# A change to a kernel

A Trainium2 kernel in raw Bass. Each change is traced through the code before it is run; then its result is given, and at the end why.

## The inputs

From the reference program:

~~~python
kernel_name = 'mk_decoder_preln_d1_seqx_r8_4b6805'
~~~

The reference program's inputs, by name, type and shape:

~~~text
x: float32 [4, 512, 128]
ctx_1024: float32 [4, 77, 128]
mask_Bx1x1xS2_bk0: bool [4, 1, 1, 77]
L0_attn_Wq: float32 [128, 128]
L0_attn_bq: float32 [128]
L0_attn_Wk: float32 [128, 128]
L0_attn_bk: float32 [128]
L0_attn_Wv: float32 [128, 128]
L0_attn_bv: float32 [128]
L0_attn_Wp: float32 [128, 128]
L0_attn_bp: float32 [128]
L0_xattn_Wq: float32 [128, 128]
L0_xattn_Wk: float32 [128, 128]
L0_xattn_Wv: float32 [128, 128]
L0_xattn_Wo: float32 [128, 128]
L0_ffn_gate_W: float32 [128, 8]
L0_ffn_gate_b: float32 [8]
L0_ffn_expert_W: float32 [8, 128, 128]
L0_ffn_expert_b: float32 [8, 128]
~~~

## The kernel

This version passes the check below. Parts that the changes do not touch are left out, as marked.

~~~python
from contextlib import ExitStack
import numpy as np
import concourse.bass as bass
from concourse import mybir
F32 = mybir.dt.float32
BF16 = mybir.dt.bfloat16
U8 = mybir.dt.uint8
ALU = mybir.AluOpType
ACT = mybir.ActivationFunctionType
X_AXIS = mybir.AxisListType.X
B, S, D, H, E = 4, 512, 128, 16, 8
DH = D // H
S2 = 77
T = S // 128
PAIRS = H // 2
GROUPS = H // 4
SCALE = float(1.0 / np.sqrt(np.float32(DH)))
MASKED = -(2.0 ** 30)
FUTURE = -3.0e38
FLOOR, LEAST_WEIGHT, TOP_K = 1e-4, 0.1, 2
LN_EPS = 1e-5
VW = DH + 1
STEP, SLOT = 8, 64
MASK_ROW, MAX_ROW, ROWS = 6, 62, 64
Q_PARTS = (0, 0, 0, 1, 1, 2)
K_PARTS = (0, 1, 2, 0, 1, 0)
STACK_DMAS = len(Q_PARTS)
TILE = 32
TILED_PEAKS = ((0, 0),)
PEAKS = [(0, (0, 1, 2, 3))] + [(1, (p, p + 1)) for p in (0, 2)] + [(t, (p,)) for t in (2, 3) for p in range(4)]
TILE_PEAKS = (((0, 0), (1, 128)), ((2, 0),), ((3, 0),))
XPEAKS = [(n, min(n + 6, T * PAIRS)) for n in range(0, T * PAIRS, 6)]
SCORES = ([[(0, j, 0)] for j in range(4)]
          + [[(0, j, 3), (128, j, 1)] for j in range(4)]
          + [[(0, j, 2), (256, j + 2, 2)] for j in (0, 1)])
PROB_PLACE = {(kt, j): (u, col) for u, unit in enumerate(SCORES) for col, j, kt in unit}
VALUES = [((0,), 1), ((1, 3), 3), ((2,), 4)]
SCORE_PAIRS = len(SCORES) // 2
XPROBS = 6
BANKS, CAUSAL_BANKS = 8, (6, 7)
SUMMED_BY_DVE = ((B - 1, 1), (B - 1, 3))
BOTH = "peak", "xpeak", "scores", "xscores"
ACT_COPY, DVE_COPY, POOL_PASS = ("act", 0.48, 0.17), ("dve", 0.61, 0.13), ("pool", 1.15, 0.1)
COSTS = {
# ... lines 45 to 49 left out
    "split_q": (0, (ACT_COPY, POOL_PASS)), "split_k": (0, (ACT_COPY, POOL_PASS)), "split_xq": (0, (ACT_COPY, POOL_PASS)),
    "split_peaks": (0, (("dve", 0.85, 0.1),)), "turn_peaks": (0.22, (("act", 0.5, 0.1), ("act", 1.25, 1.2))),
    "split_xpeaks": (0, (("dve", 0.85, 0.1),)), "turn_xpeaks": (0.22, (("act", 0.5, 0.1), ("act", 1.25, 1.2))),
    "take_mix": (0, (ACT_COPY,)), "mix": (0.43, (("dve", 0.62, 0.1),)),
    "turn_mix": (0.43, (ACT_COPY,)), "add_attention": (0.87, (("dve", 0.75, 0.13),)),
    "xvalues": (0.86, (ACT_COPY,)), "xmix": (0.43, (("dve", 0.62, 0.1),)),
    "gate": (0.25, (("dve", 0.75, 0.1), ("act", 0.25, 0.1))), "choose": (0, (("dve", 4.6, 0.1),)),
    "turn_gate": (0.07, (("act", 0.22, 0.1),)), "expert_bias": (0.25, (DVE_COPY,)), "expert": (0.86, (DVE_COPY,)),
    "sum_experts": (0, (("pool", 2.9, 0.1),)),
# ... lines 59 to 61 left out
LATENCY, HOP, SWITCH, ISSUE, LAND = 0.22, 0.05, 0.0, 0.645, 1.9
WINDOW, BUSY, COLD, FILLER, FILL = 3.413, 1.34, 0.5, 0.216, 0.7
DRAIN, FORCE, CHILL = 0.09, 0, 0
BIAS = ((0.0,) * 4,) * 8
AHEAD = {'peak': 4, 'tile_peak': 3, 'xpeak': 2, 'scores': 2, 'xscores': 5, 'expert': 5}
ORDER = ('scores', 'experts', 'cross', 'scale', 'peaks', 'prepare', 'attend', 'context')
def cost(step):
    kind, b, k = step
    if kind == "peak":
        t, heads = PEAKS[k[1]]
        n = len(heads)
        return n * (t + 3) * 128 / 2400, (("dve", 0.1 + 2 * n * (t + 1) * 128 / 960, 0.1),)
    if kind == "tile_peak":
        return (1.9, 1.3, 1.4)[k[1]], (("dve", (0.56, 0.47, 0.61)[k[1]], 0.1),)
    if kind == "xpeak":
        n = XPEAKS[k][1] - XPEAKS[k][0]
        return 0.036 * n, (("dve", 0.1 + 0.16 * n, 0.1),)
    if kind == "scores":
        return 0.22, (("act", 0.94, 0.13), ("pool", 0.6, 0.05))
    if kind == "xscores":
        return 0.22, (("act", 0.94, 0.13),)
    if kind == "values":
        return (0.86, 0.86, 0.43)[k[1]], ()
    return COSTS[kind]
def tile_of(step):
    kind, _, k = step
    if kind == "tile_peak":
        return 32, (k[2],)
    if kind in BOTH:
        return 64, (0, 1, 2, 3)
    return 16 if kind in ("values", "xvalues") else 128, (0, 1, 2, 3)
def chains():
    def norm(b, n):
        return [("ln_stats", b, n), ("ln_norm", b, n), ("turn_x", b, n)]
    c = {name: [] for name in ORDER}
    for b in range(B):
        c["prepare"] += norm(b, 0)
        if (b, 0) in TILED_PEAKS:
            c["prepare"] += [("project_kt", b, 0), ("project_qt", b, 0)]
        c["prepare"] += [("project_q", b, 0), ("project_k", b, 0), ("split_q", b, 0), ("split_k", b, 0),
                         ("project_v", b, 0)]
        if b == 0:
            c["context"] += [("context_keys", 0, 0), ("split_context", 0, 0)] + [("context_values", n, 0) for n in range(B)]
        for f in range(2):
            if (b, f) in TILED_PEAKS:
                c["peaks"] += [("tile_peak", b, (2 * f + g, i, j)) for g in range(2) for i in range(len(TILE_PEAKS))
                               for j in range(4)]
            else:
                c["peaks"] += [("peak", b, (f, u)) for u in range(len(PEAKS))]
            c["peaks"] += [("split_peaks", b, f), ("turn_peaks", b, f)]
        for g in range(GROUPS):
            c["scores"] += [("scores", b, (g, u)) for u in range(SCORE_PAIRS)]
            c["attend"] += [("values", b, (g, v)) for v in range(len(VALUES))] + [("take_mix", b, g), ("mix", b, g)]
        c["scale"] += [("turn_mix", b, 0), ("add_attention", b, 0)] + norm(b, 1)
        c["scale"] += [("project_xq", b, 0), ("split_xq", b, 0)] + [("xpeak", b, u) for u in range(len(XPEAKS))]
        c["scale"] += [("split_xpeaks", b, 0), ("turn_xpeaks", b, 0)]
        c["cross"] += [("xscores", b, n) for n in range(XPROBS // 2)]
        for g in range(GROUPS):
            c["cross"] += [("xvalues", b, g)] + [("xscores", b, n) for n in (2 * g + 3,) if n < PAIRS]
            c["cross"] += [("xmix", b, g)] + [("xscores", b, n) for n in (2 * g + 4,) if n < PAIRS]
        c["cross"] += [("turn_mix", b, 1), ("add_attention", b, 1)]
        c["experts"] += norm(b, 2) + [("gate", b, 0), ("choose", b, 0)] + [("expert", b, u) for u in range(3)]
        c["experts"] += [("turn_gate", b, 0), ("expert_bias", b, 0), ("sum_experts", b, 0)]
        for u in range(3, 2 * T):
            c["experts"] += [("expert", b, u)] + [("sum_experts", b, u // 2)] * (u % 2)
        c["experts"] += [("store", b, 0)]
    return c
def last_peak(b, f):
    return ("tile_peak", b, (2 * f + 1, len(TILE_PEAKS) - 1, 3)) if (b, f) in TILED_PEAKS else ("peak", b, (f, len(PEAKS) - 1))
def values_of(n, v=2):
    return "values", n // 4, (n % 4, v)
def xvalues_before(b, pair):
    n = H * b + 2 * pair - XPROBS
    return [("xvalues", *divmod(n // 4, 4))] if n >= 0 else []
def needs(step):
    kind, b, k = step
    free = [values_of(4 * (b - 2) + 3)] * (b >= 2)
    n = {"ln_norm": lambda: [("ln_stats", b, k)],
         "turn_x": lambda: [("ln_norm", b, k)],
         "project_kt": lambda: [("turn_x", b, 0)],
         "project_qt": lambda: [("turn_x", b, 0)],
         "project_q": lambda: [("turn_x", b, 0)] + [("stacked", b - 1, "q")] * (b > 0) + free,
         "project_k": lambda: [("turn_x", b, 0)] + [("stacked", b - 1, "k")] * (b > 0) + free,
         "project_v": lambda: [("turn_x", b, 0)] + free,
         "split_q": lambda: [("project_q", b, 0)],
         "split_k": lambda: [("project_k", b, 0)],
         "split_xq": lambda: [("project_xq", b, 0)],
         "tile_peak": lambda: [("project_kt", b, 0), ("queries", b, k[0])],
         "peak": lambda: [("stacked", b, "q"), ("stacked", b, "k")],
         "split_peaks": lambda: [last_peak(b, k)],
         "turn_peaks": lambda: [("split_peaks", b, k)] + [("scores", b - 1, (2 * k, 0))] * (b > 0),
         "scores": lambda: [("turn_peaks", b, k[0] // 2), ("stacked", b, "q"), ("stacked", b, "k")] + (
             [values_of(4 * b + k[0] - 2)] if 4 * b + k[0] >= 2 else []),
         "values": lambda: [("project_v", b, 0), ("scores", b, (k[0], (1, 3, 4)[k[1]]))] + (
             [("take_mix", *divmod(4 * b + k[0] - 1, 4))] if k[1] == 0 and 4 * b + k[0] else []),
         "take_mix": lambda: [("values", b, (k, 2))],
         "mix": lambda: [("take_mix", b, k)] + [("turn_mix", b - 1, 0)] * (k == 0 and b > 0),
         "turn_mix": lambda: [("xmix" if k else "mix", b, 3)],
         "add_attention": lambda: [("turn_mix", b, k)],
         "ln_stats": lambda: [("add_attention", b, k - 1)] * (k > 0),
         "project_xq": lambda: [("turn_x", b, 1)] + ([("stacked", b - 1, "x")] if b else [("stacked", -1, "x")]),
         "xpeak": lambda: [("stacked", b, "x"), ("stacked", -1, "x")],
         "split_xpeaks": lambda: [("xpeak", b, len(XPEAKS) - 1)],
         "turn_xpeaks": lambda: [("split_xpeaks", b, 0)],
         "xscores": lambda: [("turn_xpeaks", b, 0)] + xvalues_before(b, k),
         "xvalues": lambda: [("xscores", b, 2 * k + 1), ("context_values", b, 0)],
         "xmix": lambda: [("xvalues", b, k)] + [("turn_mix", b - 1, 1)] * (k == 0 and b > 0),
         "gate": lambda: [("turn_x", b, 2)],
         "choose": lambda: [("gate", b, 0)],
         "expert": lambda: [("turn_x", b, 2), ("choose", b, 0)],
         "turn_gate": lambda: [("choose", b, 0)],
         "expert_bias": lambda: [("turn_gate", b, 0)],
         "sum_experts": lambda: [("expert", b, 2 * k + 1), ("expert_bias", b, 0)],
         "split_context": lambda: [("context_keys", 0, 0), ("split_k", 0, 0)],
         "context_keys": lambda: [("split_k", 0, 0)],
         "store": lambda: [("sum_experts", b, 3)]}
    return n.get(kind, lambda: [])()
STACKS = {"split_q": ("q", 3, 2, 1), "split_k": ("k", 3, 2, 1), "split_xq": ("x", 3, 2, 1), "split_context": ("x", 3, 2, 1)}
def plan():
    left = {name: list(steps) for name, steps in chains().items()}
    free = dict.fromkeys(("act", "dve", "pool", "dma"), 0.0)
    tiles, issue, mode = [0.0] * 4, 3.0, None
    bank_free, bank_uses, fulls = [0.0] * BANKS, [(i, 0) for i in range(BANKS)], [0] * BANKS
    takes = [0] * BANKS
    for i in CAUSAL_BANKS:
        bank_free[i] = 8.0
    done, begun, place, steps, norms, turned = {}, {}, {}, [], [], set()
    before, full, taken = {}, {}, {}
# ... lines 190 to 193 left out
    def clock(t):
        n = int(t / WINDOW)
        for m in range(len(clocks), n + 1):
            clocks[m] = 1.0 if m and activity.get(m - 1, 0.0) >= 1.28 else COLD
        return clocks[n]
    def run(start, full, share):
        t, todo = start, full
        while todo > 1e-9:
            rate, n = clock(t), int(t / WINDOW)
            edge = (n + 1) * WINDOW + 1e-6
            part = min(todo, (edge - t) * rate)
            activity[n] = activity.get(n, 0.0) + part * share
            t, todo = t + part / rate, todo - part
        recent.append((start, t, full * share))
        return t
    def lately(t):
        total = 0.0
        for a, b, w in recent[-60:]:
            if b > t - WINDOW and a < t:
                total += w * (min(b, t) - max(a, t - WINDOW)) / max(b - a, 1e-6)
        return total
    def has_bank(step):
        return cost(step)[0] and not (step[0] == "values" and step[2][1])
    def free_at(step):
        if step[0] in BOTH:
            return [max(bank_free[i:i + 2]) for i in range(BANKS - 1)]
        return bank_free
    while any(left.values()):
        best = None
        for rank, name in enumerate(ORDER):
            if not left[name]:
                continue
            step = left[name][0]
            kind, b = step[0:2]
            if any(x not in done for x in needs(step)):
                continue
            if kind == "ln_norm" and len(norms) > 1 and norms[-2] not in turned:
                continue
            pe = cost(step)[0]
            start = max([loaded.get(step, 0.0)] + [done[x] for x in needs(step)])
            switch = False
            if pe:
# ... lines 236 to 239 left out
                    start = max(start, min(free_at(step)))
                if kind in AHEAD and len(ahead[kind]) >= AHEAD[kind]:
                    start = max(start, ahead[kind][-AHEAD[kind]])
            key = (start + SWITCH * switch + BIAS[rank][b], rank)
            if best is None or key < best[0]:
                best = (key, start, name, step, switch)
        _, start, name, step, switch = best
        kind, b, k = step
        pe, work = cost(step)
        left[name].pop(0)
# ... lines 250 to 274 left out
        for engine, busy, lag in work:
# ... lines 276 to 285 left out
        if kind in STACKS:
# ... lines 287 to 293 left out
        if pe:
            if has_bank(step):
                frees, both = free_at(step), kind in BOTH
                fit = [i for i in range(len(frees)) if frees[i] <= start]
                def crowd(i):
                    return sum(0 <= n < BANKS and bank_free[n] <= start for n in ((i - 1, i + 2) if both else (i - 1, i + 1)))
                i = min(fit, key=lambda i: (crowd(i), -frees[i])) if fit else min(range(len(frees)), key=lambda i: frees[i])
                held = range(i, i + 2) if both else (i,)
                place[step], before[step] = i, tuple(sorted({bank_uses[n] for n in held}))
                fulls[i] += 2 if both else 1
                takes[i] += 1
                full[step], taken[step] = fulls[i], takes[i]
                for n in held:
                    bank_uses[n] = i, takes[i]
                    bank_free[n] = t + HOP if kind != "values" else 1e9
                    if kind in ("project_q", "project_k", "project_xq"):
                        bank_free[n] = made[1] + 2 * HOP
                    elif kind in ("turn_peaks", "turn_xpeaks"):
                        bank_free[n] = made[0] + 2 * HOP
                    elif kind == "scores":
                        bank_free[n] = made[0] + 2 * HOP
            elif kind == "values":
                first = ("values", b, (k[0], 0))
                place[step], full[step], taken[step] = place[first], full[first], taken[first]
        if kind == "take_mix":
            bank_free[place[("values", b, (k, 0))]] = t
        if kind in AHEAD:
            ahead[kind].append(t)
        if kind == "ln_norm":
# ... lines 323 to 326 left out
SCHEDULE, PLACE, BEFORE, FULL, TAKEN = plan()
def uses(*kinds):
    return {x: n + 1 for n, x in enumerate(x for x in SCHEDULE if x[0] in kinds)}
STATS = uses("ln_stats")
NORM = uses("ln_norm")
NORMS = list(NORM)
def decoder_layer(nc, x, ctx_t, mask, wq, bq, wk, bk, wq_t, bq_t, wk_t, bk_t, wv, bv, wp, bp, xwq, xwk,
                  xwv, xwo,
                  gate_w, gate_b, expert_w, expert_b, out):
    with ExitStack() as stack:
        def sb(name, shape, dt=F32):
            return stack.enter_context(nc.sbuf_tensor(name, shape, dt))
        def sem(name):
            return stack.enter_context(nc.semaphore(name))
        banks = stack.enter_context(nc.psum_tensor("banks", [128, BANKS, 512], F32))
# ... lines 342 to 356 left out
        rank = sb("rank", [128, T, E])
# ... lines 358 to 375 left out
        full = {n: sb(f"full_{n}", [D, S]) for n in kinds}
        parts = {n: sb(f"parts_{n}", [D, 3, S], BF16) for n in kinds}
        q_stack = sb("q_stack", [128, 2, PAIRS, S], BF16)
        k_stack = sb("k_stack", [128, 2, PAIRS, S], BF16)
        xq_stack = sb("xq_stack", [128, PAIRS, S], BF16)
        xk_stack = sb("xk_stack", [128, PAIRS, B * S2], BF16)
        v_s = sb("v_s", [128, 2, T, H, VW])
        xv_s = sb("xv_s", [128, B, H, VW])
        peaks = sb("peaks", [128, 2, T, 4, 2])
        peak_rest = sb("peak_rest", [128, 2, T, 4, 2])
        peak_parts = sb("peak_parts", [128, 2, T, 2, 2, 4], BF16)
# ... lines 387 to 391 left out
        probs = sb("probs", [128, 2, 10, 512])
        xprobs = sb("xprobs", [128, XPROBS, 512])
        mix_t = sb("mix_t", [128, 2, 512])
        share = sb("share", [128, 2, 2, T, 4])
        mixed = sb("mixed", [128, 2, T, D])
        mixed_t = sb("mixed_t", [D, 2, S])
        g = {n: sb(f"g_{n}", [128, T, E]) for n in
# ... lines 399 to 414 left out
        cleared, cleared_by_dve, cleared_by_act = sem("cleared"), sem("cleared_by_dve"), sem("cleared_by_act")
# ... lines 416 to 427 left out
        stacked = {n: [sem(f"stacked_{n}{i}") for i in range(2)] for n in kinds}
# ... lines 429 to 436 left out
        dve_chain, pool_chain = sem("dve_chain"), sem("pool_chain")
        block = stack.enter_context(nc.Block())
        FIRST = [(wk_ts[:], wk_t), (wq_ts[:], wq_t), (bk_ts[:], bk_t), (bq_ts[:], bq_t)]
        SECOND = [(wq_s[:], wq), (bq_s[:], bq), (wk_s[:], wk), (bk_s[:], bk)]
        FOR_V = [(wv_s[:], wv), (bv_s[:], bv.partition_broadcast(128))]
        REST = [(xwk_s[:], xwk), (ctx_s[:], ctx_t), (mask_s[:], mask.partition_broadcast(128)), (xwv_s[:], xwv),
# ... lines 443 to 445 left out
        CLEARED = ["zeros", "ones_b", "minus_half", "ident", "spread_slot", "ident_b", "causal", "v_s", "xk_stack", "xv_s",
                   "expert_b_s", "rank"]
        N_XK = STACK_DMAS + 1 + 1 + 2
        PROJECTED = {"project_q": "q", "project_k": "k", "project_xq": "x"}
        SPLIT = {"split_q": "q", "split_k": "k", "split_xq": "x"}
        def wait_cleared(eng, name):
            eng.wait_ge(cleared, CLEARED.index(name) + 1)
        def wide(a):
            return a[:].unsqueeze(2).broadcast_to([128, T, E])
        def bank_of(step, s=0):
            return banks[:, PLACE[step] + s]
        def both_banks(step):
            return banks[:, PLACE[step]:PLACE[step] + 2]
        def full_of(step):
            return bank_full[PLACE[step]]
        def taken_of(step):
            return bank_taken[PLACE[step]]
        def wait_full(eng, step):
            eng.wait_ge(full_of(step), FULL[step])
        def wait_taken(eng, step):
            eng.wait_ge(taken_of(step), TAKEN[step])
        def summed_by_pool(n):
            return sum(divmod(m, T) not in SUMMED_BY_DVE for m in range(n))
        def lane(a, j):
            return a[TILE * j:TILE * j + TILE]
        def in_slot(a, s, rows=ROWS):
            return a[SLOT * s:SLOT * s + rows]
# ... lines 473 to 485 left out
            def stack_free(b):
                if b >= 2:
                    wait_full(sp, values_of(4 * (b - 2) + 3))
            def copy_rows(n, nth, of, stack, cols, done):
                for part, ready in enumerate((high_ready[n], middle_ready[n], low_ready[n])):
                    sp.wait_ge(ready, nth)
                    for i in range(len(of)):
                        if of[i] == part:
                            sp.dma_start(stack[i:128:STEP], parts[n][:, part, 0:cols]).then_inc(done, 16)
# ... lines 495 to 536 left out
        def _(pool):
            gp = nc.gpsimd
            chain = [0]
            def link(ins):
                chain[0] += 1
                ins.then_inc(pool_chain, 1)
                pool.wait_ge(pool_chain, chain[0])
            def clear(buffer):
                v = buffer[:] if buffer.dtype == F32 else buffer[:].bitcast(F32)
                return gp.memset(v, 0.0)
# ... lines 547 to 560 left out
            for step in SCHEDULE:
# ... lines 562 to 564 left out
                    pool.wait_ge(var_ready, STATS[step])
                    gp.tensor_tensor(rstd[:, n], var[:, n], minus_half[:], ALU.pow).then_inc(rstd_ready, 1)
                elif kind == "turn_x" and (b, k) == (0, 0):
                    wait_taken(pool, step)
                    gp.memset(v_s[:, :, :, :, DH:DH + 1], 1.0).then_inc(cleared, 1)
                elif kind in PROJECTED:
                    n = PROJECTED[kind]
                    wait_taken(pool, step)
                    gp.tensor_tensor(full[n][:], full[n][:], parts[n][:, 0], ALU.subtract).then_inc(rest_ready[n], 1)
                elif kind in SPLIT:
# ... lines 575 to 577 left out
                    if kind == "split_k" and b == 0:
                        clear(xq_stack)
                        clear(xk_stack).then_inc(cleared, 1)
                        gp.memset(xv_s[:, :, :, DH:DH + 1], 1.0).then_inc(cleared, 1)
                        clear(expert_b_s).then_inc(cleared, 1)
                        for e in range(E):
                            last = gp.memset(rank[:, :, e:e + 1], float(E - e))
# ... lines 585 to 618 left out
        def _(act):
            ac = nc.scalar
            def clear_queries(i):
                v = q_stack[:, i].rearrange("p a q -> p (a q)").bitcast(F32)
                ac.copy(v, zeros[:].broadcast_to([128, PAIRS * S // 2])).then_inc(cleared_by_act, 1)
# ... lines 624 to 628 left out
            for step in SCHEDULE:
                kind, b, k = step
                if kind == "context_values":
                    wait_full(act, step)
                    if b == 0:
                        wait_cleared(act, "xv_s")
                    ac.copy(xv_s[0:S2, b, :, 0:DH], bank_of(step)[0:S2, 0:D].rearrange("p (h d) -> p h d", h=H)
                            ).then_inc(taken_of(step), 1)
                elif kind == "turn_x":
                    wait_full(act, step)
# ... lines 639 to 713 left out
                    ac.activation(xprobs[0:S2, n % XPROBS:n % XPROBS + 2, :], both_banks(step)[0:S2], ACT.Exp, scale=SCALE
                                  ).then_inc(taken_of(step), 1)
                elif kind == "take_mix":
                    values = ("values", b, (k, 0))
                    wait_full(act, values)
                    if k or b:
                        wait_full(act, ("mix", b, k - 1) if k else ("mix", b - 1, 3))
                    ac.copy(mix_t[:, 0], bank_of(values)).then_inc(taken_of(values), 1)
                elif kind == "xvalues":
                    wait_full(act, step)
                    if k or b:
                        wait_full(act, ("xmix", b, k - 1) if k else ("xmix", b - 1, 3))
                    ac.copy(mix_t[:, 1], bank_of(step)).then_inc(taken_of(step), 1)
                elif kind == "turn_mix":
                    wait_full(act, step)
# ... lines 729 to 736 left out
        def _(dve):
            ve = nc.vector
            chain = [0]
            def link(ins):
                chain[0] += 1
                ins.then_inc(dve_chain, 1)
                dve.wait_ge(dve_chain, chain[0])
# ... lines 744 to 751 left out
            for step in SCHEDULE:
# ... lines 753 to 788 left out
                elif kind == "project_v":
                    if b == 0:
                        dve.wait_ge(v_loaded, 16 * len(FOR_V))
                    if b >= 2:
                        wait_full(dve, values_of(4 * (b - 2) + 3))
                    wait_full(dve, step)
                    ve.tensor_tensor(v_s[:, b % 2, :, :, 0:DH], bank_of(step).rearrange("p (t h d) -> p t h d", t=T, h=H),
                                     bv_s[:].rearrange("p (h d) -> p h d", h=H).unsqueeze(1).broadcast_to([128, T, H, DH]),
                                     ALU.add).then_inc(taken_of(step), 1)
                elif kind == "peak":
# ... lines 799 to 836 left out
                elif kind in ("mix", "xmix"):
                    i = int(kind == "xmix")
                    wait_full(dve, step)
                    ps = bank_of(step).rearrange("p (t j c) -> p t j c", t=T, j=4)
                    if k == 0 and b:
                        wait_full(dve, ("turn_mix", b - 1, i))
                    link(ve.reciprocal(share[:, i, k % 2], ps[:, :, :, DH]))
                    ve.tensor_tensor(mixed[:, i, :, 32 * k:32 * k + 32].rearrange("p t (j d) -> p t j d", j=4),
                                     ps[:, :, :, 0:DH], share[:, i, k % 2].unsqueeze(3).broadcast_to([128, T, 4, DH]),
                                     ALU.mult).then_inc(taken_of(step), 1)
                elif kind == "add_attention":
                    st = state[:, b].rearrange("p t d -> p (t d)")
# ... lines 849 to 864 left out
                    link(ve.tensor_tensor(g["scores"][:], bank_of(step)[:, 0:T * E].rearrange("p (t e) -> p t e", t=T),
                                          gate_b_s[:].unsqueeze(1).broadcast_to([128, T, E]), ALU.add))
                    ve.tensor_scalar(g["scores"][:], g["scores"][:], FLOOR, None, ALU.max).then_inc(taken_of(step), 1)
# ... lines 868 to 875 left out
                    link(ve.tensor_reduce(g1["sum"][:], g["exp"][:], X_AXIS, ALU.add))
# ... lines 877 to 914 left out
        def _(pe):
            te = nc.tensor
            def bank_free(step):
                for i, n in BEFORE[step]:
                    if n:
                        pe.wait_ge(bank_taken[i], n)
                    elif i in CAUSAL_BANKS:
                        pe.wait_ge(causal_ready, 2)
            def product(weight, moving, step, tiles=False):
                bank_free(step)
                if not tiles:
                    last = te.matmul(bank_of(step), weight[:], moving, start=True, stop=True)
                else:
                    cols = weight.shape[-1]
                    for t in range(T):
                        last = te.matmul(bank_of(step)[:, cols * t:cols * t + cols], moving[:, 128 * t:128 * t + 128],
                                         weight[:], start=True, stop=True)
                last.then_inc(full_of(step), 1)
            def turn(src, step):
                bank_free(step)
                for t in range(T):
                    last = te.transpose(bank_of(step)[:, 128 * t:128 * t + 128], src(t), ident[:])
                last.then_inc(full_of(step), 1)
# ... lines 938 to 948 left out
            for step in SCHEDULE:
# ... lines 950 to 1084 left out
                elif kind == "values":
                    grp, v = k
                    tiles, u = VALUES[v]
                    pe.wait_ge(causal_done, 5 * (4 * b + grp) + u + 1)
                    if v == 0:
                        if b == 0 and grp == 0:
                            wait_cleared(pe, "v_s")
                        wait_taken(pe, ("project_v", b, 0))
                        bank_free(step)
                    for kt in tiles:
                        for j in range(4):
                            slot, col = PROB_PLACE[(kt, j)]
                            last = te.matmul(bank_of(step)[32 * j:32 * j + VW, 128 * kt:S], v_s[:, b % 2, kt, 4 * grp + j],
                                             probs[:, grp % 2, slot, col:col + S - 128 * kt],
                                             start=(kt == 0), stop=(kt == 2), skip_group_check=True)
                    if v == 2:
                        last.then_inc(full_of(step), 1)
                elif kind == "xscores":
# ... lines 1103 to 1108 left out
                elif kind == "xvalues":
                    for pair in (2 * k, 2 * k + 1):
                        wait_taken(pe, ("xscores", b, pair))
                    if b == 0 and k == 0:
                        wait_taken(pe, ("context_values", B - 1, 0))
                    bank_free(step)
                    for j in range(4):
                        last = te.matmul(bank_of(step)[32 * j:32 * j + VW, :], xv_s[0:S2, b, 4 * k + j],
                                         xprobs[0:S2, (H * b + 4 * k + j) % XPROBS], start=True, stop=True)
                    last.then_inc(full_of(step), 1)
                elif kind in ("mix", "xmix"):
                    i = int(kind == "xmix")
                    wait_taken(pe, ("xvalues", b, k) if i else ("values", b, (k, 0)))
                    turn(lambda t: mix_t[:, i, 128 * t:128 * t + 128], step)
                elif kind == "turn_mix":
                    wait_taken(pe, ("xmix" if k else "mix", b, 3))
                    turn(lambda t: mixed[:, k, t], step)
                elif kind == "add_attention":
                    wait_taken(pe, ("turn_mix", b, k))
# ... lines 1128 to 1147 left out
def kernel(**inputs):
# ... lines 1149 to 1151 left out
    def by_slot(w):
        return w.reshape(*w.shape[:-1], PAIRS, 2, DH).swapaxes(-3, -2).swapaxes(-2, -1).reshape(w.shape)
    def by_tile(w):
        return w.reshape(*w.shape[:-1], GROUPS, 4, DH).swapaxes(-3, -2).reshape(w.shape)
    arrays = {
        "x": a["x"],
        "ctx_t": a["ctx_1024"].transpose(2, 0, 1).reshape(D, B * S2),
        "mask": a["mask_Bx1x1xS2_bk0"].reshape(B * S2),
        "wq": by_slot(a["L0_attn_Wq"]), "bq": by_slot(a["L0_attn_bq"]).reshape(D, 1),
        "wk": by_slot(a["L0_attn_Wk"]), "bk": by_slot(a["L0_attn_bk"]).reshape(D, 1),
        "wq_t": by_tile(a["L0_attn_Wq"]), "bq_t": by_tile(a["L0_attn_bq"]).reshape(D, 1),
        "wk_t": by_tile(a["L0_attn_Wk"]), "bk_t": by_tile(a["L0_attn_bk"]).reshape(D, 1),
        "wv": a["L0_attn_Wv"], "bv": a["L0_attn_bv"],
        "wp": a["L0_attn_Wp"], "bp": a["L0_attn_bp"],
        "xwq": by_slot(a["L0_xattn_Wq"].T), "xwk": by_slot(a["L0_xattn_Wk"].T),
        "xwv": a["L0_xattn_Wv"].T, "xwo": a["L0_xattn_Wo"].T,
        "gate_w": a["L0_ffn_gate_W"], "gate_b": a["L0_ffn_gate_b"],
        "expert_w": a["L0_ffn_expert_W"], "expert_b": a["L0_ffn_expert_b"],
    }
    arrays = {k: np.ascontiguousarray(v) for k, v in arrays.items()}
    nc = bacc.Bacc("TRN2", target_bir_lowering=False, num_devices=1)
    args = [nc.dram_tensor(f"in_{k}", v.shape, mybir.dt.from_np(v.dtype), kind="ExternalInput").ap()
            for k, v in arrays.items()]
    out = nc.dram_tensor("out", (B, S, D), F32, kind="ExternalOutput").ap()
# ... lines 1176 to 1180 left out
~~~

## The check

Each version is built for the chip and then run in the instruction-level simulator with its race detector on. The run must end, and the outputs must be finite and agree with the reference within bounds. A version can fail by a data race, a semaphore race, a deadlock, NaN or inf, wrong values, a read of memory that it has not written, or a refusal by the build. The simulator fills memory that was never written with NaN and refuses most reads of bytes that still belong to an earlier tile. The race detector takes semaphore waits and drains, with what follows from them, as order. Queue order serves between TensorE's matmuls and transposes, except in the row-tile case below; on another engine it does not order a compute instruction's write after an earlier compute instruction's read, whatever the distance. It also counts as data races, when nothing orders them, two engines on one PSUM bank and 32-partition quadrant, reads included; two matmuls from different row tiles of one tiling mode into one bank and quadrant; and two Pool instructions in which different Q7 cores both read or both write the same 16 partitions, the cores being counted from each operand's start partition. A wait on an engine's compute instruction covers its earlier compute instructions. Most reads of SBUF or PSUM bytes last written under another tensor's name are refused, padding included.

## Change 1, to the kernel above

~~~diff
--- before.py
+++ after.py
@@ -50,9 +50,9 @@
     "split_q": (0, (ACT_COPY, POOL_PASS)), "split_k": (0, (ACT_COPY, POOL_PASS)), "split_xq": (0, (ACT_COPY, POOL_PASS)),
     "split_peaks": (0, (("dve", 0.85, 0.1),)), "turn_peaks": (0.22, (("act", 0.5, 0.1), ("act", 1.25, 1.2))),
     "split_xpeaks": (0, (("dve", 0.85, 0.1),)), "turn_xpeaks": (0.22, (("act", 0.5, 0.1), ("act", 1.25, 1.2))),
-    "take_mix": (0, (ACT_COPY,)), "mix": (0.43, (("dve", 0.62, 0.1),)),
+    "take_mix": (0, (ACT_COPY,)), "mix": (0.43, (("dve", 0.75, 0.1),)),
     "turn_mix": (0.43, (ACT_COPY,)), "add_attention": (0.87, (("dve", 0.75, 0.13),)),
-    "xvalues": (0.86, (ACT_COPY,)), "xmix": (0.43, (("dve", 0.62, 0.1),)),
+    "xmix": (0.43, (("dve", 0.75, 0.1),)),
     "gate": (0.25, (("dve", 0.75, 0.1), ("act", 0.25, 0.1))), "choose": (0, (("dve", 4.6, 0.1),)),
     "turn_gate": (0.07, (("act", 0.22, 0.1),)), "expert_bias": (0.25, (DVE_COPY,)), "expert": (0.86, (DVE_COPY,)),
     "sum_experts": (0, (("pool", 2.9, 0.1),)),
@@ -62,7 +62,8 @@
 LATENCY, HOP, SWITCH, ISSUE, LAND = 0.22, 0.05, 0.0, 0.645, 1.9
 WINDOW, BUSY, COLD, FILLER, FILL = 3.413, 1.34, 0.5, 0.216, 0.7
 DRAIN, FORCE, CHILL = 0.09, 0, 0
-BIAS = ((0.0,) * 4,) * 8
+SLACK, LEAD, LATER, STEEP = 0.3, 0.8, 0.0, 0.0
+GAIN = {"cross": 1.0, "context": 1.0, "scale": 1.0, "peaks": 1.0, "experts": 1.0, "prepare": 1.0, "scores": 1.0, "attend": 1.0}
 AHEAD = {'peak': 4, 'tile_peak': 3, 'xpeak': 2, 'scores': 2, 'xscores': 5, 'expert': 5}
 ORDER = ('scores', 'experts', 'cross', 'scale', 'peaks', 'prepare', 'attend', 'context')
 def cost(step):
@@ -82,6 +83,8 @@
         return 0.22, (("act", 0.94, 0.13),)
     if kind == "values":
         return (0.86, 0.86, 0.43)[k[1]], ()
+    if kind == "xvalues":
+        return 0.86, (ACT_COPY,) * (k % 2)
     return COSTS[kind]
 def tile_of(step):
     kind, _, k = step
@@ -111,14 +114,15 @@
             c["peaks"] += [("split_peaks", b, f), ("turn_peaks", b, f)]
         for g in range(GROUPS):
             c["scores"] += [("scores", b, (g, u)) for u in range(SCORE_PAIRS)]
-            c["attend"] += [("values", b, (g, v)) for v in range(len(VALUES))] + [("take_mix", b, g), ("mix", b, g)]
+            c["attend"] += [("values", b, (g, v)) for v in range(len(VALUES))]
+            c["attend"] += [("take_mix", b, g // 2), ("mix", b, g // 2)] * (g % 2)
         c["scale"] += [("turn_mix", b, 0), ("add_attention", b, 0)] + norm(b, 1)
         c["scale"] += [("project_xq", b, 0), ("split_xq", b, 0)] + [("xpeak", b, u) for u in range(len(XPEAKS))]
         c["scale"] += [("split_xpeaks", b, 0), ("turn_xpeaks", b, 0)]
         c["cross"] += [("xscores", b, n) for n in range(XPROBS // 2)]
         for g in range(GROUPS):
             c["cross"] += [("xvalues", b, g)] + [("xscores", b, n) for n in (2 * g + 3,) if n < PAIRS]
-            c["cross"] += [("xmix", b, g)] + [("xscores", b, n) for n in (2 * g + 4,) if n < PAIRS]
+            c["cross"] += [("xmix", b, g // 2)] * (g % 2) + [("xscores", b, n) for n in (2 * g + 4,) if n < PAIRS]
         c["cross"] += [("turn_mix", b, 1), ("add_attention", b, 1)]
         c["experts"] += norm(b, 2) + [("gate", b, 0), ("choose", b, 0)] + [("expert", b, u) for u in range(3)]
         c["experts"] += [("turn_gate", b, 0), ("expert_bias", b, 0), ("sum_experts", b, 0)]
@@ -145,7 +149,7 @@
          "project_v": lambda: [("turn_x", b, 0)] + free,
          "split_q": lambda: [("project_q", b, 0)],
          "split_k": lambda: [("project_k", b, 0)],
-         "split_xq": lambda: [("project_xq", b, 0)],
+         "split_xq": lambda: [("project_xq", b, 0)] + [("xvalues", b - 1, 3)] * (b > 0),
          "tile_peak": lambda: [("project_kt", b, 0), ("queries", b, k[0])],
          "peak": lambda: [("stacked", b, "q"), ("stacked", b, "k")],
          "split_peaks": lambda: [last_peak(b, k)],
@@ -153,10 +157,10 @@
          "scores": lambda: [("turn_peaks", b, k[0] // 2), ("stacked", b, "q"), ("stacked", b, "k")] + (
              [values_of(4 * b + k[0] - 2)] if 4 * b + k[0] >= 2 else []),
          "values": lambda: [("project_v", b, 0), ("scores", b, (k[0], (1, 3, 4)[k[1]]))] + (
-             [("take_mix", *divmod(4 * b + k[0] - 1, 4))] if k[1] == 0 and 4 * b + k[0] else []),
-         "take_mix": lambda: [("values", b, (k, 2))],
+             [("take_mix", *divmod(2 * b + k[0] // 2 - 1, 2))] if k[1] == 0 and k[0] % 2 == 0 and 4 * b + k[0] else []),
+         "take_mix": lambda: [("values", b, (2 * k + 1, 2))],
          "mix": lambda: [("take_mix", b, k)] + [("turn_mix", b - 1, 0)] * (k == 0 and b > 0),
-         "turn_mix": lambda: [("xmix" if k else "mix", b, 3)],
+         "turn_mix": lambda: [("xmix" if k else "mix", b, 1)],
          "add_attention": lambda: [("turn_mix", b, k)],
          "ln_stats": lambda: [("add_attention", b, k - 1)] * (k > 0),
          "project_xq": lambda: [("turn_x", b, 1)] + ([("stacked", b - 1, "x")] if b else [("stacked", -1, "x")]),
@@ -165,7 +169,7 @@
          "turn_xpeaks": lambda: [("split_xpeaks", b, 0)],
          "xscores": lambda: [("turn_xpeaks", b, 0)] + xvalues_before(b, k),
          "xvalues": lambda: [("xscores", b, 2 * k + 1), ("context_values", b, 0)],
-         "xmix": lambda: [("xvalues", b, k)] + [("turn_mix", b - 1, 1)] * (k == 0 and b > 0),
+         "xmix": lambda: [("xvalues", b, 2 * k + 1)] + [("turn_mix", b - 1, 1)] * (k == 0 and b > 0),
          "gate": lambda: [("turn_x", b, 2)],
          "choose": lambda: [("gate", b, 0)],
          "expert": lambda: [("turn_x", b, 2), ("choose", b, 0)],
@@ -177,6 +181,28 @@
          "store": lambda: [("sum_experts", b, 3)]}
     return n.get(kind, lambda: [])()
 STACKS = {"split_q": ("q", 3, 2, 1), "split_k": ("k", 3, 2, 1), "split_xq": ("x", 3, 2, 1), "split_context": ("x", 3, 2, 1)}
+def remaining(chains):
+    follow, length = {}, {}
+    for steps in chains.values():
+        for n, step in enumerate(steps):
+            for x in needs(step):
+                if x[0] == "stacked":
+                    x = ({"q": "split_q", "k": "split_k", "x": "split_xq"}[x[2]], x[1], 0) if x[1] >= 0 else ("split_context", 0, 0)
+                elif x[0] == "queries":
+                    x = ("project_qt", x[1], 0)
+                follow.setdefault(x, []).append(step)
+            if n + 1 < len(steps) and steps[n + 1][1] == step[1]:
+                follow.setdefault(step, []).append(steps[n + 1])
+    def measure(step):
+        if step not in length:
+            pe, work = cost(step)
+            length[step] = pe + sum(busy + lag for _, busy, lag in work) + (6.0 if step[0] in STACKS else 0.0) + max(
+                (measure(x) for x in follow.get(step, ())), default=0.0)
+        return length[step]
+    for steps in chains.values():
+        for step in reversed(steps):
+            measure(step)
+    return length
 def plan():
     left = {name: list(steps) for name, steps in chains().items()}
     free = dict.fromkeys(("act", "dve", "pool", "dma"), 0.0)
@@ -213,14 +239,16 @@
                 total += w * (min(b, t) - max(a, t - WINDOW)) / max(b - a, 1e-6)
         return total
     def has_bank(step):
-        return cost(step)[0] and not (step[0] == "values" and step[2][1])
+        return cost(step)[0] and not (step[0] == "values" and (step[2][1] or step[2][0] % 2)) and not (
+            step[0] == "xvalues" and step[2] % 2)
     def free_at(step):
         if step[0] in BOTH:
             return [max(bank_free[i:i + 2]) for i in range(BANKS - 1)]
         return bank_free
+    weight = remaining(chains())
     while any(left.values()):
-        best = None
-        for rank, name in enumerate(ORDER):
+        ready = []
+        for name in ORDER:
             if not left[name]:
                 continue
             step = left[name][0]
@@ -229,7 +257,7 @@
                 continue
             if kind == "ln_norm" and len(norms) > 1 and norms[-2] not in turned:
                 continue
-            pe = cost(step)[0]
+            pe, work = cost(step)
             start = max([loaded.get(step, 0.0)] + [done[x] for x in needs(step)])
             switch = False
             if pe:
@@ -240,10 +268,10 @@
                     start = max(start, min(free_at(step)))
                 if kind in AHEAD and len(ahead[kind]) >= AHEAD[kind]:
                     start = max(start, ahead[kind][-AHEAD[kind]])
-            key = (start + SWITCH * switch + BIAS[rank][b], rank)
-            if best is None or key < best[0]:
-                best = (key, start, name, step, switch)
-        _, start, name, step, switch = best
+            due = max(start, free[work[0][0]] - (pe + LEAD if pe else 0)) if work else start
+            ready.append((due, weight[step] * GAIN[name] + LATER * b, start, name, step, switch))
+        first = min(ready)[0]
+        _, _, start, name, step, switch = max((r for r in ready if r[0] <= first + SLACK), key=lambda r: r[1] - STEEP * r[0])
         kind, b, k = step
         pe, work = cost(step)
         left[name].pop(0)
@@ -300,23 +328,26 @@
                 i = min(fit, key=lambda i: (crowd(i), -frees[i])) if fit else min(range(len(frees)), key=lambda i: frees[i])
                 held = range(i, i + 2) if both else (i,)
                 place[step], before[step] = i, tuple(sorted({bank_uses[n] for n in held}))
-                fulls[i] += 2 if both else 1
+                fulls[i] += 2 if both or kind in ("values", "xvalues") else 1
                 takes[i] += 1
-                full[step], taken[step] = fulls[i], takes[i]
+                full[step], taken[step] = fulls[i] - (kind in ("values", "xvalues")), takes[i]
                 for n in held:
                     bank_uses[n] = i, takes[i]
-                    bank_free[n] = t + HOP if kind != "values" else 1e9
+                    bank_free[n] = t + HOP if kind not in ("values", "xvalues") else 1e9
                     if kind in ("project_q", "project_k", "project_xq"):
                         bank_free[n] = made[1] + 2 * HOP
                     elif kind in ("turn_peaks", "turn_xpeaks"):
                         bank_free[n] = made[0] + 2 * HOP
                     elif kind == "scores":
                         bank_free[n] = made[0] + 2 * HOP
-            elif kind == "values":
-                first = ("values", b, (k[0], 0))
-                place[step], full[step], taken[step] = place[first], full[first], taken[first]
+            else:
+                group = k[0] if kind == "values" else k
+                first = ("values", b, (group - group % 2, 0)) if kind == "values" else ("xvalues", b, group - group % 2)
+                place[step], full[step], taken[step] = place[first], full[first] + group % 2, taken[first]
+                if kind == "xvalues":
+                    bank_free[place[step]] = t + HOP
         if kind == "take_mix":
-            bank_free[place[("values", b, (k, 0))]] = t
+            bank_free[place[("values", b, (2 * k, 0))]] = t
         if kind in AHEAD:
             ahead[kind].append(t)
         if kind == "ln_norm":
@@ -379,8 +410,8 @@
         k_stack = sb("k_stack", [128, 2, PAIRS, S], BF16)
         xq_stack = sb("xq_stack", [128, PAIRS, S], BF16)
         xk_stack = sb("xk_stack", [128, PAIRS, B * S2], BF16)
-        v_s = sb("v_s", [128, 2, T, H, VW])
-        xv_s = sb("xv_s", [128, B, H, VW])
+        v_s = sb("v_s", [128, 2, T, VW + 2 * H * VW])
+        xv_s = sb("xv_s", [128, B, VW + 2 * H * VW])
         peaks = sb("peaks", [128, 2, T, 4, 2])
         peak_rest = sb("peak_rest", [128, 2, T, 4, 2])
         peak_parts = sb("peak_parts", [128, 2, T, 2, 2, 4], BF16)
@@ -392,7 +423,7 @@
         probs = sb("probs", [128, 2, 10, 512])
         xprobs = sb("xprobs", [128, XPROBS, 512])
         mix_t = sb("mix_t", [128, 2, 512])
-        share = sb("share", [128, 2, 2, T, 4])
+        share = sb("share", [128, 2, 2, T * 4, 2])
         mixed = sb("mixed", [128, 2, T, D])
         mixed_t = sb("mixed_t", [D, 2, S])
         g = {n: sb(f"g_{n}", [128, T, E]) for n in
@@ -466,6 +497,13 @@
             eng.wait_ge(taken_of(step), TAKEN[step])
         def summed_by_pool(n):
             return sum(divmod(m, T) not in SUMMED_BY_DVE for m in range(n))
+        def heads_of(b):
+            return v_s[:, b % 2, :, VW:].rearrange("p t (h c) -> p t h c", c=2 * VW)
+        def context_heads_of(b):
+            return xv_s[0:S2, b, VW:].rearrange("p (h c) -> p h c", c=2 * VW)
+        def padded(a, h):
+            start = 2 * VW * h + VW * (1 - h // 4 % 2)
+            return a[:, start:start + 2 * VW]
         def lane(a, j):
             return a[TILE * j:TILE * j + TILE]
         def in_slot(a, s, rows=ROWS):
@@ -565,8 +603,8 @@
                     pool.wait_ge(var_ready, STATS[step])
                     gp.tensor_tensor(rstd[:, n], var[:, n], minus_half[:], ALU.pow).then_inc(rstd_ready, 1)
                 elif kind == "turn_x" and (b, k) == (0, 0):
-                    wait_taken(pool, step)
-                    gp.memset(v_s[:, :, :, :, DH:DH + 1], 1.0).then_inc(cleared, 1)
+                    link(gp.memset(v_s[:], 0.0))
+                    gp.memset(v_s[:, :, :, VW + DH::2 * VW], 1.0).then_inc(cleared, 1)
                 elif kind in PROJECTED:
                     n = PROJECTED[kind]
                     wait_taken(pool, step)
@@ -578,7 +616,8 @@
                     if kind == "split_k" and b == 0:
                         clear(xq_stack)
                         clear(xk_stack).then_inc(cleared, 1)
-                        gp.memset(xv_s[:, :, :, DH:DH + 1], 1.0).then_inc(cleared, 1)
+                        link(gp.memset(xv_s[:], 0.0))
+                        gp.memset(xv_s[:, :, VW + DH::2 * VW], 1.0).then_inc(cleared, 1)
                         clear(expert_b_s).then_inc(cleared, 1)
                         for e in range(E):
                             last = gp.memset(rank[:, :, e:e + 1], float(E - e))
@@ -632,7 +671,7 @@
                     wait_full(act, step)
                     if b == 0:
                         wait_cleared(act, "xv_s")
-                    ac.copy(xv_s[0:S2, b, :, 0:DH], bank_of(step)[0:S2, 0:D].rearrange("p (h d) -> p h d", h=H)
+                    ac.copy(context_heads_of(b)[:, :, 0:DH], bank_of(step)[0:S2, 0:D].rearrange("p (h d) -> p h d", h=H)
                             ).then_inc(taken_of(step), 1)
                 elif kind == "turn_x":
                     wait_full(act, step)
@@ -714,15 +753,15 @@
                     ac.activation(xprobs[0:S2, n % XPROBS:n % XPROBS + 2, :], both_banks(step)[0:S2], ACT.Exp, scale=SCALE
                                   ).then_inc(taken_of(step), 1)
                 elif kind == "take_mix":
-                    values = ("values", b, (k, 0))
+                    values = ("values", b, (2 * k + 1, 2))
                     wait_full(act, values)
                     if k or b:
-                        wait_full(act, ("mix", b, k - 1) if k else ("mix", b - 1, 3))
+                        wait_full(act, ("mix", b, 0) if k else ("mix", b - 1, 1))
                     ac.copy(mix_t[:, 0], bank_of(values)).then_inc(taken_of(values), 1)
-                elif kind == "xvalues":
+                elif kind == "xvalues" and k % 2:
                     wait_full(act, step)
-                    if k or b:
-                        wait_full(act, ("xmix", b, k - 1) if k else ("xmix", b - 1, 3))
+                    if k > 1 or b:
+                        wait_full(act, ("xmix", b, 0) if k > 1 else ("xmix", b - 1, 1))
                     ac.copy(mix_t[:, 1], bank_of(step)).then_inc(taken_of(step), 1)
                 elif kind == "turn_mix":
                     wait_full(act, step)
@@ -792,7 +831,7 @@
                     if b >= 2:
                         wait_full(dve, values_of(4 * (b - 2) + 3))
                     wait_full(dve, step)
-                    ve.tensor_tensor(v_s[:, b % 2, :, :, 0:DH], bank_of(step).rearrange("p (t h d) -> p t h d", t=T, h=H),
+                    ve.tensor_tensor(heads_of(b)[:, :, :, 0:DH], bank_of(step).rearrange("p (t h d) -> p t h d", t=T, h=H),
                                      bv_s[:].rearrange("p (h d) -> p h d", h=H).unsqueeze(1).broadcast_to([128, T, H, DH]),
                                      ALU.add).then_inc(taken_of(step), 1)
                 elif kind == "peak":
@@ -837,12 +876,12 @@
                 elif kind in ("mix", "xmix"):
                     i = int(kind == "xmix")
                     wait_full(dve, step)
-                    ps = bank_of(step).rearrange("p (t j c) -> p t j c", t=T, j=4)
+                    ps = bank_of(step).rearrange("p (n c) -> p n c", c=32)[:, :, 0:2 * VW].rearrange("p n (g d) -> p n g d", g=2)
                     if k == 0 and b:
                         wait_full(dve, ("turn_mix", b - 1, i))
                     link(ve.reciprocal(share[:, i, k % 2], ps[:, :, :, DH]))
-                    ve.tensor_tensor(mixed[:, i, :, 32 * k:32 * k + 32].rearrange("p t (j d) -> p t j d", j=4),
-                                     ps[:, :, :, 0:DH], share[:, i, k % 2].unsqueeze(3).broadcast_to([128, T, 4, DH]),
+                    ve.tensor_tensor(mixed[:, i].rearrange("p t (j g d) -> p (t j) g d", j=4, d=DH)[:, :, 2 * k:2 * k + 2],
+                                     ps[:, :, :, 0:DH], share[:, i, k % 2].unsqueeze(3).broadcast_to([128, T * 4, 2, DH]),
                                      ALU.mult).then_inc(taken_of(step), 1)
                 elif kind == "add_attention":
                     st = state[:, b].rearrange("p t d -> p (t d)")
@@ -1086,7 +1125,7 @@
                     grp, v = k
                     tiles, u = VALUES[v]
                     pe.wait_ge(causal_done, 5 * (4 * b + grp) + u + 1)
-                    if v == 0:
+                    if v == 0 and grp % 2 == 0:
                         if b == 0 and grp == 0:
                             wait_cleared(pe, "v_s")
                         wait_taken(pe, ("project_v", b, 0))
@@ -1094,9 +1133,9 @@
                     for kt in tiles:
                         for j in range(4):
                             slot, col = PROB_PLACE[(kt, j)]
-                            last = te.matmul(bank_of(step)[32 * j:32 * j + VW, 128 * kt:S], v_s[:, b % 2, kt, 4 * grp + j],
-                                             probs[:, grp % 2, slot, col:col + S - 128 * kt],
-                                             start=(kt == 0), stop=(kt == 2), skip_group_check=True)
+                            last = te.matmul(bank_of(step)[32 * j:32 * j + 2 * VW, 128 * kt:S], padded(v_s[:, b % 2, kt], 4 * grp + j),
+                                             probs[:, grp % 2, slot, col:col + S - 128 * kt], start=(kt == 0 and grp % 2 == 0),
+                                             stop=(kt == 2 and grp % 2 == 1), skip_group_check=True)
                     if v == 2:
                         last.then_inc(full_of(step), 1)
                 elif kind == "xscores":
@@ -1111,17 +1150,19 @@
                         wait_taken(pe, ("xscores", b, pair))
                     if b == 0 and k == 0:
                         wait_taken(pe, ("context_values", B - 1, 0))
-                    bank_free(step)
+                    if k % 2 == 0:
+                        bank_free(step)
                     for j in range(4):
-                        last = te.matmul(bank_of(step)[32 * j:32 * j + VW, :], xv_s[0:S2, b, 4 * k + j],
-                                         xprobs[0:S2, (H * b + 4 * k + j) % XPROBS], start=True, stop=True)
+                        last = te.matmul(bank_of(step)[32 * j:32 * j + 2 * VW, :], padded(xv_s[0:S2, b], 4 * k + j),
+                                         xprobs[0:S2, (H * b + 4 * k + j) % XPROBS], start=(k % 2 == 0), stop=(k % 2 == 1),
+                                         skip_group_check=True)
                     last.then_inc(full_of(step), 1)
                 elif kind in ("mix", "xmix"):
                     i = int(kind == "xmix")
-                    wait_taken(pe, ("xvalues", b, k) if i else ("values", b, (k, 0)))
+                    wait_taken(pe, ("xvalues", b, 2 * k + 1) if i else ("values", b, (2 * k + 1, 2)))
                     turn(lambda t: mix_t[:, i, 128 * t:128 * t + 128], step)
                 elif kind == "turn_mix":
-                    wait_taken(pe, ("xmix" if k else "mix", b, 3))
+                    wait_taken(pe, ("xmix" if k else "mix", b, 1))
                     turn(lambda t: mixed[:, k, t], step)
                 elif kind == "add_attention":
                     wait_taken(pe, ("turn_mix", b, k))
@@ -1153,6 +1194,8 @@
         return w.reshape(*w.shape[:-1], PAIRS, 2, DH).swapaxes(-3, -2).swapaxes(-2, -1).reshape(w.shape)
     def by_tile(w):
         return w.reshape(*w.shape[:-1], GROUPS, 4, DH).swapaxes(-3, -2).reshape(w.shape)
+    def by_mix(w):
+        return w.reshape(2, 2, 4, DH, D).transpose(2, 0, 1, 3, 4).reshape(D, D)
     arrays = {
         "x": a["x"],
         "ctx_t": a["ctx_1024"].transpose(2, 0, 1).reshape(D, B * S2),
@@ -1162,9 +1205,9 @@
         "wq_t": by_tile(a["L0_attn_Wq"]), "bq_t": by_tile(a["L0_attn_bq"]).reshape(D, 1),
         "wk_t": by_tile(a["L0_attn_Wk"]), "bk_t": by_tile(a["L0_attn_bk"]).reshape(D, 1),
         "wv": a["L0_attn_Wv"], "bv": a["L0_attn_bv"],
-        "wp": a["L0_attn_Wp"], "bp": a["L0_attn_bp"],
+        "wp": by_mix(a["L0_attn_Wp"]), "bp": a["L0_attn_bp"],
         "xwq": by_slot(a["L0_xattn_Wq"].T), "xwk": by_slot(a["L0_xattn_Wk"].T),
-        "xwv": a["L0_xattn_Wv"].T, "xwo": a["L0_xattn_Wo"].T,
+        "xwv": a["L0_xattn_Wv"].T, "xwo": by_mix(a["L0_xattn_Wo"].T),
         "gate_w": a["L0_ffn_gate_W"], "gate_b": a["L0_ffn_gate_b"],
         "expert_w": a["L0_ffn_expert_W"], "expert_b": a["L0_ffn_expert_b"],
     }
~~~

### Trace

1. The hunks in order:
- COSTS, BIAS, SLACK, GAIN, `cost`: planning numbers; `xvalues` costs ACT only for odd k.
- `chains`, `needs`: `take_mix`, `mix`, `xmix` run per two groups, k in 0, 1; `split_xq` gets one more plan dependence.
- `remaining`, `plan` selection: a weight per step and a choice from a `ready` list.
- `has_bank`, FULL, TAKEN, PLACE: two groups share one PSUM bank.
- `v_s`, `xv_s`: 297 floats per row. `share`: `[128,2,2,16,2]`.
- Pool: memsets zero all of `v_s` and `xv_s`, then write the ones; `wait_taken(pool, step)` goes.
- ACT: `context_values`, `take_mix` and `xvalues` are reindexed.
- DVE: `project_v` writes through `heads_of`; `mix` uses new views.
- PE: 18-column weights, accumulation over two groups, new waits.
- Host: `by_mix` for `wp` and `xwo`.

2. Does `padded` place heads correctly? VW = 9. Head h has values at 9+18h..16+18h and its one at 17+18h. Head 0: start 9, so data is in rows 0..8 and zeros in 9..17. Head 4 (odd group): start 72; zeros 72..80, data 81..89, hence rows 9..17. Head 15: start 270, end 288, within 297. `VW + DH::2*VW` gives 17, 35, ..., 287, sixteen ones. The placement is right.

3. Does accumulation lose a group? At group 0, kt 0, each j starts in its own 32-partition quadrant over all 512 columns. Group 1 has start False everywhere, so it adds zeros to rows 0..8 and data to 9..17. The Trainium skill says `first_mm` clears bits on the written quadrants of the bank; the j outputs begin at partitions 0, 32, 64 and 96, so no start clears another quadrant. `xvalues` starts on k even and adds on k odd. The sums are right.

4. Can another step enter the shared bank between the groups? `bank_free[n]` becomes 1e9 until `take_mix`, or until odd `xvalues`. At most two banks are held; six stay, and any two held banks leave an adjacent pair for `BOTH`. Nothing enters.

5. Semaphore values: if `fulls[i]` was 5, the first values step makes it 7 and FULL 6; the odd group gets 7. PE increments on v == 2 of each group, giving 6 then 7. TAKEN is one value, incremented once by ACT. `values_of` for an even group waits 6, for an odd group 7. For `xvalues` k = 0 and 1 the same holds. These counts agree.

6. Plan code: even `xvalues` has empty `work`, and `due` handles that. Names differ in `ready`, so tuple comparison ends there. `remaining` follows chain edges within one batch and needs edges forward; a path runs through scores, values, scale, cross and experts of a batch, about a hundred deep, with memoisation. No cycle appears: `split_xq` of b needs `xvalues` of b-1, which precedes it. Lines 236 to 239 and 250 to 285 are left out.

7. `mix_t` reuse: `take_mix` k=1 waits `mix` (b,0), and k=0 waits `mix` (b-1,1). `xvalues` k=3 waits `xmix` (b,0), and k=1 waits `xmix` (b-1,1). PE finishes its read in each case. `share` slot 0 is rewritten at b+1 after DVE waits `turn_mix` (b-1), which itself waited for `mix` (b-1,1). The WAR is closed, for `mixed` also.

8. Shapes: the bank viewed as n=16, c=32, cut to 18 and split g=2, d=9 gives `[128,16,2,9]`. The reciprocal reads `[128,16,2]`, matching `share[:, i, k % 2]`. `mixed` as `p (t j) g d` merges strides 128 and 32 legally; column 32j+8g+d holds head 4g+j. `by_mix` orders weight rows (j, g, d), so the product agrees. Three free dims as before, one PSUM input.

9. SBUF: `v_s` grows from 4608 to 9504 bytes, `xv_s` from 2304 to 4752, `share` by 256. Growth is small against the large listed buffers.

10. `xv_s` clearing: `link` makes the ones follow the zeros, and `cleared` rises after the ones. ACT's first `context_values` (b == 0) has `wait_cleared(act, "xv_s")` before writing. Later ones follow it on ACT. Closed by that line.

11. `v_s` clearing: does anything order `link(gp.memset(v_s[:], 0.0))` before DVE's first write? Formerly the Pool wrote only column DH and DVE wrote 0:DH, disjoint bytes. Now the zeroing covers the same bytes as `ve.tensor_tensor(heads_of(b)[:, :, :, 0:DH], ...)`. That branch at b = 0 waits `v_loaded` and `wait_full(dve, step)`. Neither is incremented by Pool, and no `wait_cleared` for `v_s` stands there. PE's `wait_cleared(pe, "v_s")` is in `values`, after `project_v`, so it orders readers only.

12. Could the order be transitive? `rstd_ready` for n = 0 is incremented before the memset; the next one, for `ln_stats` (1,0), comes after `project_v` (0) in the prepare chain. `rest_ready` follows the memset, but its printed consumers are the splits, shown in the costs as ACT and Pool. PE's `project_v` would need a wait that leads back to the memset or to a later Pool instruction. A bank's previous user, or the queries of `tile_peak`, might supply one; those DVE and PE lines, and part of the Pool's, are left out. The printed lines give no such edge.

13. For b = 1 the Pool's second `rstd_ready` precedes `ln_norm` (1,0) on DVE, so half 1 of `v_s` is ordered. Only half 0 is exposed.

14. Weighing: the layout, the counts, the accumulation and the host permutation hold. The remaining fault is the Pool's full clear of `v_s` against the first DVE write of projected values, with overlapping bytes and no printed order. A data race is the forecast; an edge in the unprinted lines is the chief way to a pass.

Verdict before the run: it fails with a data race (chance of passing: 45 in 100).

### Result

The version failed with a data race.

~~~text
RaceCondition: Single-core race (core 0)
WRITE(v_s) without proper synchronization with prior op WRITE(v_s) which is Pool instruction #17, but this WRITE is only synchronized with Pool instructions through #16.
Prior Instruction I-250 :  PL Memset out=[dt.float32@v_s_set:[[2376, 128], [1, 2376]]] mode=Const constant=0  update:S[pool_chain]++1
Current Instruction I-1278 : DVE TensorTensor wait:S[bank_full1]>=5 out=[dt.float32@v_s_set+9:[[2376, 128], [297, 4], [18, 16], [1, 8]]] in=[dt.float32@banks_set+512:[[4096, 128], [1, 512]], dt.float32@bv_s_set:[[128, 128], [0, 4], [1, 128]]] op=AluOpType.add  update:S[bank_taken1]++1
~~~

## Trying a fix

Step 11 found it. Pool #17, I-250, is `link(gp.memset(v_s[:], 0.0))`; I-1278 is the `project_v` add on DVE, ordered only through #16. DVE needs the `cleared` count of `v_s`, which the ones' memset raises after the zeros. The `xv_s` writer already waits.

~~~diff
--- before.py
+++ after.py
@@ -829,4 +829,5 @@
                     if b == 0:
                         dve.wait_ge(v_loaded, 16 * len(FOR_V))
+                        wait_cleared(dve, "v_s")
                     if b >= 2:
                         wait_full(dve, values_of(4 * (b - 2) + 3))
~~~

The wait asks for `cleared` at 8, reached only after the zeros and the ones, so the first DVE write and all later ones follow both memsets. The Pool branch waits for nothing but its own `pool_chain`, so a cycle is unlikely, and later `cleared` increments come from the same ordered engine. The main risk is a second fault in the new bank sharing or schedule, resting on left-out lines; a pass is likelier. Chance of passing: 84 in 100.

The patched version passed the check.

The pass confirms that the new wait orders DVE's first write of `v_s` after the clear; the patched version was not run on a chip. It cures the fault and keeps the whole change. It gives up the overlap of DVE's `project_v` add at b = 0 with both memsets, the ones' included, though those write other bytes. The `xv_s` writer needs no mending. That the eighth `cleared` increment belongs to `v_s` rests on the list and on partly left-out Pool lines.

## Why change 1 failed

Two engines that write the same bytes need an order between them, made by a semaphore wait directly or through other waits. The rule is the check's, and the Trainium skill's overview says likewise that engines run in parallel and that unsynchronised access to the same memory is a hazard.

In the passing kernel Pool wrote only `DH:DH + 1` and DVE only `0:DH`, disjoint bytes, so no wait was needed. A chip is exposed too: a late zeroing could wipe projected values. How often it would happen is not run.

The trace in hindsight. Step 11 decided it, and step 12 correctly placed the first `rstd_ready` before the memset. The result settles step 12's doubt: no left-out line supplies an edge.

Step 7 is false in "rewritten at b+1 after DVE waits `turn_mix` (b-1)": at batch b+1 the code waits for `turn_mix` of batch b, which had waited for `mix` (b,1). The closure stands.

Steps 12 and 13 rested partly on left-out lines, step 13 in placing `ln_norm` on DVE. Step 6 also left part of `plan` open; the patched version's pass shows no fault there.

To carry over. When a clear is widened from bytes that no other engine wrote to a whole buffer, check that every engine writing into it, not only its readers, is ordered after the clear, by its own wait or through other waits.
